# A change to a kernel

A Trainium2 kernel in raw Bass. Each change is traced through the code before it is run; then its result is given, and at the end why.

## The inputs

From the reference program:

~~~python
kernel_name = 'mk_gnn_resnorm_d2_gnn_r8_48f0ff'
~~~

The reference program's inputs, by name, type and shape:

~~~text
x: float32 [6250, 128]
src: int32 [206250]
dst: int32 [206250]
edge_attr_64: float32 [206250, 64]
L0_gnn_W_pre: float32 [320, 128]
L0_gnn_b_pre: float32 [128]
L0_gnn_W_post1: float32 [1664, 128]
L0_gnn_b_post1: float32 [128]
L0_gnn_W_post2: float32 [128, 128]
L0_gnn_b_post2: float32 [128]
L1_gnn_gcn_w: float32 [128, 128]
L1_gnn_gcn_b: float32 [128]
L1_gnn_gat_w: float32 [128, 256]
L1_gnn_att_src: float32 [2, 128]
L1_gnn_att_dst: float32 [2, 128]
L1_gnn_gat_b: float32 [128]
L1_gnn_ln_gamma: float32 [128]
L1_gnn_ln_beta: float32 [128]
~~~

## The kernel

This version passes the check below. Parts that the changes do not touch are left out, as marked.

~~~python
from contextlib import ExitStack
import concourse.bass as bass
from concourse import mybir
F32 = mybir.dt.float32
BF16 = mybir.dt.bfloat16
F16 = mybir.dt.float16
I32 = mybir.dt.int32
ALU = mybir.AluOpType
ACT = mybir.ActivationFunctionType
ds = bass.ds
N = 6250
E = 206250
NP = 6400
NB = NP // 128
CH = 512
NPR = (E + 2 * CH - 1) // (2 * CH)
NCH = 2 * NPR
EP = NCH * CH
COLS = EP // 128
W = 32
# ... lines 21 to 28 left out
WD = 6
DW = 30
DB = WD * DW
# ... lines 32 to 39 left out
KW = 64 + W
GROUPS = [(g * 512, min(512, NP - g * 512)) for g in range((NP + 511) // 512)]
class Entry:
    def __init__(self, i, o):
        self.i, self.o = i, o
    def at(self, n=0):
        return self.i + (self.o + n)
    def slot(self, m):
        return self.o % m
    def uses(self, m, n=0):
        return (self.i + (self.o + m * (1 + n))) // m
    def first(self, m):
        return isinstance(self.i, int) and self.i + self.o < m
def pipeline(eng, T, U, D, stages):
    for i in range(D):
        for lag, f in stages:
            if i >= lag:
                f(Entry(i // U * U, i % U - lag))
    with eng.bass.Fori(D, T, U, engines=bass.OrderedEngineSet([eng.engine])) as i:
        for k in range(U):
            for lag, f in stages:
                f(Entry(i, k - lag))
    for k in range(D):
        for lag, f in stages:
            if k < lag:
                f(Entry(T, k - lag))
class Chain:
    def __init__(self, eng, sem):
        self.eng, self.sem, self.n = eng, sem, 0
# ... lines 69 to 76 left out
def build(nc, d, out, upto=99):
    with ExitStack() as top:
        def sem(name):
            return top.enter_context(nc.semaphore(name))
        def sbt(stack, name, shape, dt=F32):
            return stack.enter_context(nc.sbuf_tensor(name, shape, dt))
# ... lines 83 to 89 left out
        MD = dram("MD", [NCH, 128, 12], I32)
        DF = dram("DF", [EP])
        TBI = dram("TBI", [2 * TP], I32)
        TBF = dram("TBF", [TP], F32)
        X1D = dram("X1D", [NP, 128])
        XS = dram("XS", [NP, 128])
        RPD = dram("RPD", [NP])
        VL = dram("VL", [EP + 384, 2])
        WTD = dram("WTD", [2, NR * 128])
        TAB = dram("TAB", [NP, 130])
        ADT = dram("ADT", [NP, 2])
# ... lines 101 to 104 left out
        tb = sbt(top, "tb", [128, 4 * CH], I32)
        ident = sbt(top, "ident", [128, 128])
# ... lines 107 to 112 left out
        s_sync = sem("s_sync")
        s_pad = sem("s_pad")
        l_gw = sem("l_gw")
        with ExitStack() as ph:
# ... lines 117 to 120 left out
            dn = sbt(ph, "dn", [128, COLS], I32)
            dp = sbt(ph, "dp", [128, COLS], I32)
# ... lines 123 to 127 left out
            mc = sbt(ph, "mc", [128, 3, 128, 12], I32)
            hl = sbt(ph, "hl", [128, 2, CH], I32)
            vo = sbt(ph, "vo", [128, 3, CH, 2])
            vp = sbt(ph, "vp", [128, 6])
            rows = vo[0:1, :, :, :].rearrange("a g c k -> a (g c k)")[:, 0:7 * (NCH + 1)].rearrange("a (r n) -> a r n", r=7)
            rowi = hl[0:1, :, 0:NCH + 1]
            pf = vo[:, 2, 0:NCH, 0]
            tmp = sbt(ph, "tmp", [128, 2, NPR])
            cols = sbt(ph, "cols", [128, 7])
            odd = sbt(ph, "odd", [128, 1], I32)
            tabf = sbt(ph, "tabf", [128, 2, TJ])
            tabi = sbt(ph, "tabi", [128, 2, TJ], I32)
# ... lines 140 to 180 left out
            def _(e):
                e.memset(ident[:, :], 0.0).then_inc(p_c, 1)
                e.wait_ge(p_c, 1)
                e.affine_select(out=ident[:, :], in_=ident[:, :], compare_op=ALU.not_equal, fill=1.0,
# ... lines 185 to 207 left out
                e.dma_start(tb[0:1, 0:2 * TMAX].rearrange("a (k n) -> a k n", k=2), TBI.rearrange("(a k n) -> a k n", a=1, k=2)[:, :, 0:TMAX]).then_inc(p_fin, 16)
# ... lines 209 to 211 left out
            def _(e):
                e.wait_ge(p_in, 48)
                e.wait_ge(p_c, 3)
                for b in range(NB):
# ... lines 216 to 223 left out
                    if b == 0:
                        e.wait_ge(p_rw, 1)
                        for k in range(2):
                            n = (NPR, NCH)[k]
# ... lines 228 to 230 left out
            def _(e):
                for k in range(2):
                    e.dma_start(rowi[0:1, k, 0:NCH],
                                d["lin"][1:1 + EP].rearrange("(a c b) -> a c b", a=1, b=CH)[:, :, k * (CH - 1)],
                                allow_slow_non_contiguous=True).then_inc(p_row, 16)
                def chunks(g):
                    n = min(128, NCH - g * 128)
                    e.dma_start(mc[0:n, g % 3, :, :], d["meta"][g * 128:g * 128 + n, :, :]).then_inc(p_mc[g], 16)
                chunks(0)
                e.dma_start(dn[:, :], d["lin"][1:1 + EP].rearrange("(p t) -> p t", p=128)).then_inc(p_idx, 16)
                e.dma_start(dp[:, :], d["lin"][0:EP].rearrange("(p t) -> p t", p=128)).then_inc(p_idx, 16)
                for g in range(1, 3):
                    chunks(g)
                e.wait_ge(p_c, 3)
                for k in range(8):
                    e.mul(acc[:, 3 + k // 4, k % 4 * 1600:(k % 4 + 1) * 1600], ones[:, 0:1].to_broadcast([128, 1600]), 0.0).then_inc(p_z, 1)
                for b in range(NB):
                    g = b // 5
                    e.wait_ge(p_mm, b + 1)
                    if b % 5 == 0 and g >= 2:
                        e.wait_ge(p_out[g % 2], 32 * (g // 2))
                    e.copy(stg[:, g % 2, b % 5, :], pw[b % 4][:, 0:256]).then_inc(p_ev, 1)
                for g in range(4):
                    n = min(128, NCH - g * 128)
                    e.wait_ge(p_v, g + 1)
                    e.dma_start(VL[g * 128 * CH:(g * 128 + n) * CH, :].rearrange("(c x) k -> c x k", c=n),
                                vo[0:n, g % 3, :, :]).then_inc(p_vo, 16)
                    e.dma_start(MD[g * 128:g * 128 + n, :, :], mc[0:n, g % 3, :, :]).then_inc(p_md, 16)
                    if g == 0:
                        e.wait_ge(p_md, 16)
                        chunks(3)
                e.wait_ge(p_c, 11)
                e.dma_start(VL[EP:EP + 384, :].rearrange("(p k) x -> p (k x)", k=3), vp[:, :]).then_inc(p_vp, 16)
                e.wait_ge(p_vp, 16)
                e.wait_ge(p_vo, 64)
                e.wait_ge(p_md, 64)
            @blk.vector
            def _(e):
                ch = Chain(e, p_d)
                R = lambda k: rows[0:1, k, 0:NCH]
                e.wait_ge(p_row, 32)
                ch(e.tensor_copy(R(1), rowi[0:1, 0, 0:NCH]))
                ch(e.tensor_copy(R(2), rowi[0:1, 1, 0:NCH]))
                ch(e.memset(R(6), 1.0))
                ch.sync()
                ch(e.tensor_tensor(rowi[0:1, 0, 0:NCH], R(2), R(1), ALU.subtract))
                ch.sync()
                ch(e.tensor_scalar(rowi[0:1, 1, 0:NCH], rowi[0:1, 0, 0:NCH], 5, None, ALU.arith_shift_right))
                ch.sync()
                Q = lambda k: rows[0:1, k, 0:NPR]
                ch(e.tensor_tensor(Q(3), rowi[0:1, 1, 0:NCH:2], rowi[0:1, 1, 1:NCH:2], ALU.max))
                ch.sync()
                ch(e.tensor_scalar(Q(4), Q(3), 2.0, 2.0, ALU.mult, ALU.add))
                ch.sync()
                ch(e.tensor_tensor_scan(Q(5), Q(6), Q(4), 0.0, ALU.mult, ALU.add))
# ... lines 286 to 292 stand in the diff
                    ch(e.tensor_scalar(o, o, m, m, ALU.arith_shift_right, ALU.arith_shift_left))
                    ch.sync()
                    ch(e.tensor_scalar(tb[0:1, TK + k:TK + k + 1], o, float(-TLESS), None, ALU.add))
                ch.sync()
                e.engine_nop().then_inc(p_rw, 1)
                e.wait_ge(p_bc, 2)
                e.wait_ge(p_c, 9)
                ch(e.tensor_scalar(cols[:, 4:5], cols[:, 5:6], float(WB0), float(-WB0), ALU.is_ge, ALU.mult))
                ch.sync()
                ch(e.tensor_tensor(nid[:, :], cols[:, 5:6], cols[:, 4:5], ALU.add))
                ch(e.tensor_copy(ob[:, 0, 0:NPR], pb[0][:, 0:NPR]))
                ch(e.tensor_copy(pf[:, :], pb[1][:, 0:NCH]))
                ch(e.tensor_scalar(odd[:, :], odd[:, :], 1, None, ALU.bitwise_and))
                ch.sync()
                ch(e.tensor_copy(cols[:, 6:7], odd[:, :]))
                ch(e.tensor_tensor(tmp[:, 0, 0:NPR], pf[:, 1:NCH:2], pf[:, 0:NCH:2], ALU.subtract))
                ch.sync()
                ch(e.tensor_scalar(tmp[:, 0, 0:NPR], tmp[:, 0, 0:NPR], float(-W // 2), None, ALU.add))
                ch.sync()
                ch(e.scalar_tensor_tensor(ob[:, 1, 0:NPR], tmp[:, 0, 0:NPR], cols[:, 6:7], pf[:, 0:NCH:2],
                                          ALU.mult, ALU.add))
                ch.sync()
                for j in range(TJ):
                    t = tcol[:, j:j + 1]
                    ch(e.tensor_scalar(tmp[:, 0, 0:NPR], ob[:, 0, 0:NPR], t, None, ALU.is_le))
                    ch.sync()
                    ch(e.tensor_reduce(cols[:, 0:1], tmp[:, 0, 0:NPR], mybir.AxisListType.X, ALU.add))
                    ch.sync()
                    ch(e.tensor_scalar(tabf[:, 0, j:j + 1], cols[:, 0:1], -1.0, None, ALU.add))
                    ch.sync()
                    ch(e.tensor_scalar(tmp[:, 0, 0:NPR], iotaC[:, 0:NPR], tabf[:, 0, j:j + 1], None, ALU.is_equal))
                    ch.sync()
                    for k in range(2):
                        ch(e.tensor_tensor(tmp[:, 1, 0:NPR], tmp[:, 0, 0:NPR], ob[:, k, 0:NPR], ALU.mult))
                        ch.sync()
                        ch(e.tensor_reduce(cols[:, 1 + k:2 + k], tmp[:, 1, 0:NPR], mybir.AxisListType.X, ALU.add))
                        ch.sync()
                    ch(e.tensor_tensor(cols[:, 3:4], t, cols[:, 1:2], ALU.subtract))
                    ch.sync()
                    ch(e.tensor_scalar(cols[:, 4:5], cols[:, 3:4], float(W // 2), cols[:, 2:3], ALU.mult, ALU.add))
                    ch(e.tensor_scalar(tabf[:, 0, j:j + 1], tabf[:, 0, j:j + 1], 2.0, cols[:, 6:7], ALU.mult, ALU.add))
                    ch.sync()
                    ch(e.tensor_scalar(tabf[:, 1, j:j + 1], cols[:, 4:5], float(N), None, ALU.min))
                    ch.sync()
                ch.sync()
                e.tensor_copy(tabi[:, :, :], tabf[:, :, :]).then_inc(p_tab, 1)
# ... lines 339 to 346 left out
                for g in range(4):
                    n = min(128, NCH - g * 128)
# ... lines 349 to 376 left out
        if upto < 2:
            return
        phase_n1(nc, d, locals())
        if upto < 3:
            return
        with ExitStack() as mid:
            gw = sbt(mid, "gw", [128, 128])
            gwT = sbt(mid, "gwT", [128, 2, 128])
            at = sbt(mid, "at", [128, 2, 2])
            gb = sbt(mid, "gb", [128, 3, 128])
            phase_sum(nc, d, locals())
            phase_gcn(nc, d, locals())
        if upto < 5:
            return
        phase_gat(nc, d, locals())
        phase_n3(nc, d, locals(), out)
def wait(e, s, v):
    if not isinstance(v, int) or v > 0:
        e.wait_ge(s, v)
def keep(e, regs, j, b):
    e.reg_mov(regs[j.slot(len(regs))], b)
    return b
def kept(e, regs, j):
    return e.snap(regs[j.slot(len(regs))], min_val=0, max_val=N)
def wait_sync(e, s, v, pad):
    e.wait_ge(s, v)
    e.sem_inc(pad, 1)
def load_T(e, tb, k):
    return e.value_load(tb[0:1, TK + k:TK + k + 1], min_val=NCH - TLESS, max_val=TMAX - TLESS) + TLESS
def chunk_of(e, tb, j):
    return e.value_load(tb[0:1, ds(j.at(), 1)], min_val=0, max_val=NCH - 1)
def pair_of(e, tb, j):
    return e.value_load(tb[0:1, ds(j.at(), 1)], min_val=0, max_val=NCH - 2)
def wait_pair(e, s, j, n):
    if j.o % 2 == 0:
        e.wait_ge(s[j.slot(4) // 2], n * j.uses(4))
def base_of(e, tb, j):
    return e.value_load(tb[0:1, ds(j.at() + TMAX, 1)], min_val=0, max_val=N)
def phase_l0(nc, d, v):
    sbt, pst = v["sbt"], v["pst"]
    used = []
    def sem(name):
        used.append(nc.alloc_semaphore(name=name))
        return used[-1]
    acc, baseF, tb = v["acc"], v["baseF"], v["tb"]
# ... lines 422 to 435 stand in the diff
        BS = sbt(ph, "BS", [128, 2, 2, CH])
        SN = sbt(ph, "SN", [128, 2, 2, 128])
        I2 = sbt(ph, "I2", [128, 2, W])
        Z = pst(ph, "Z", [128, CH])
        ET = [pst(ph, f"ET{k}", [128, CH]) for k in range(2)]
        SS = pst(ph, "SS", [128, 512])
        SX = pst(ph, "SX", [128, 512])
        BK = [pst(ph, f"BK{k}", [128, CH]) for k in range(2)]
        TT = pst(ph, "TT", [128, 512])
# ... lines 445 to 456 stand in the diff
        s_d2 = sem("l_d2")
        s_r = sem("l_r")
        s_a1 = sem("l_a1")
        s_p2 = sem("l_p2")
        s_p2t = sem("l_p2t")
        s_e1 = sem("l_e1")
        s_t1 = sem("l_t1")
        s_d3 = sem("l_d3")
        s_p3 = [sem(f"l_p3{a}") for a in range(2)]
        s_a2 = [sem(f"l_a2{a}") for a in range(2)]
        s_sq = sem("l_sq")
        s_p4 = sem("l_p4")
        s_e2 = sem("l_e2")
        s_d4a = sem("l_d4a")
        s_d4b = sem("l_d4b")
        s_i = sem("l_i")
        s_pool = v["s_pool"]
# ... lines 474 to 499 stand in the diff
                for h in range(2):
                    e.dma_start(WB[64:KW, k + h, :], Btab[ds(bases[h], W), :]).then_inc(l_in[r], 16)
                if not j.first(4):
                    wait_sync(e, s_zr, done, s_sync)
                e.dma_start(dstb[64:KW, two, :].rearrange("p a n -> p (a n)"),
                            DF[ds(e0, 2 * CH)].partition_broadcast(W)).then_inc(l_db[r], 16)
            def load_dst(j):
# ... lines 507 to 525 stand in the diff
                                         bass.IndirectOffsetOnAxis(ap=ms[:, k, s:s + 1], axis=0)).then_inc(l_g[k], 16)
            pipeline(e, T, U, D, [(0, gather)])
        @blk.vector
        def _(e):
            e.memset(ST[:, :, :, :], 0.0).then_inc(s_i, 1)
            e.memset(SN[:, :, :, :], 0.0).then_inc(s_i, 1)
            halves = ident[:, :].rearrange("p (a h n) -> p a h n", a=2, h=2)
            e.tensor_tensor(I2[:, :, :], halves[:, :, 0, :], halves[:, :, 1, :], ALU.add).then_inc(s_i, 1)
            e.wait_ge(s_i, 3)
            T = load_T(e, tb, 0)
            def d1(j):
                k = j.slot(4)
                wait_pair(e, l_db, j, 16)
                e.tensor_scalar(ZR[64:KW, k, :], dstb[64:KW, k, :], baseF[64:KW, ds(j.at(), 1)], nid[64:KW, 0:1],
# ... lines 540 to 548 stand in the diff
                if not j.first(4):
                    wait(e, s_p4, j.at(-3))
                e.scalar_tensor_tensor(oh[:, k, :, :], iotaW[:, 0:W].unsqueeze(1).to_broadcast([128, 8, W]),
                                       baseF[:, ds(j.at(), 1)],
                                       md[:, k, :].unsqueeze(2).to_broadcast([128, 8, W]),
                                       ALU.add, ALU.is_equal).then_inc(s_oh, 1)
            def d3(j):
                k, q = j.slot(4), j.slot(2)
                wait(e, s_p2t, j.at(1))
                wait_pair(e, l_m, j, 16)
                if not j.first(1):
                    wait(e, s_d3, j.at())
                e.tensor_tensor_scan(ST[:, q, 0, :], mm2[:, k // 2, 0, ds(k % 2 * CH, CH)], ET[q][:, :], ST[:, 1 - q, 0, CH - 1:CH],
                                     ALU.mult, ALU.max)
                e.tensor_tensor_scan(ST[:, q, 1, :], mm2[:, k // 2, 1, ds(k % 2 * CH, CH)], ET[q][:, :], ST[:, 1 - q, 1, CH - 1:CH],
                                     ALU.max, ALU.min).then_inc(s_d3, 1)
            regs = [e.alloc_register(f"l_base{k}") for k in range(4)]
            def base(j):
                keep(e, regs, j, base_of(e, tb, j))
            def d4(j, S, n, lo, turn, s_out):
                b = kept(e, regs, j)
                wait(e, s_t1, turn)
                if not j.first(1):
                    wait(e, s_out, j.at())
                a = acc[:, lo:lo + n, ds(b, W)]
                e.tensor_tensor(a, a, S, ALU.add).then_inc(s_out, 1)
            def d4a(j):
                d4(j, S1v[j.slot(2)], 3, 0, j.at(1), s_d4a)
            def d4b(j):
                d4(j, S2v[j.slot(2)], 2, 3, j.at(3), s_d4b)
            pipeline(e, T, U, D, [(6, d4a), (8, d4b), (4, base), (2, d2), (0, d1), (3, hot), (4, d3)])
        @blk.scalar
# ... lines 581 to 589 stand in the diff
                k = j.slot(4)
                wait(e, s_oh, j.at(1))
                e.copy(ohb[:, k, :, :], oh[:, k, 0:4, :]).then_inc(s_a1, 1)
            def masks(j):
                if j.o % 2:
                    return
                c = pair_of(e, tb, j)
                r = j.slot(4) // 2
                if not j.first(4):
                    wait(e, s_d3, j.at(-2))
                    e.sem_inc(s_pad, 1)
                e.dma_start(mm2[:, r, :, :], MM[:, ds(c * CH, 2 * CH)].partition_broadcast(128)).then_inc(l_m[r], 16)
            def back(j, a):
                q = j.slot(2)
                wait(e, s_p3[a], j.at(1))
                e.copy(BS[:, q, a, :], BK[a][:, :]).then_inc(s_a2[a], 1)
            def a2a(j):
                back(j, 0)
            def a2b(j):
                back(j, 1)
            def e1(j):
                wait(e, s_p2, j.at(1))
                if j.first(1):
                    e.wait_ge(s_i, 3)
                if not j.first(2):
                    wait(e, s_t1, j.at(-1))
                q = j.slot(2)
                p = slice(2 * q * W, (2 * q + 2) * W)
                e.copy(SN[p, q, :, :], SS[p, 0:256].rearrange("p (a n) -> p a n", a=2)).then_inc(s_e1, 1)
            def e2(j):
                wait(e, s_p4, j.at(1))
                wait(e, s_t1, j.at(1))
                q = j.slot(2)
                p = slice(2 * (1 - q) * W, 2 * (2 - q) * W)
                e.copy(SN[p, q, :, :], SX[p, 0:256].rearrange("p (a n) -> p a n", a=2)).then_inc(s_e2, 1)
            pipeline(e, T, U, D, [(5, e1), (2, a1), (2, masks), (3, half), (5, a2a), (5, a2b), (6, e2)])
        @blk.tensor
        def _(e):
            e.wait_ge(l_we, 64)
            e.wait_ge(s_i, 3)
            T = load_T(e, tb, 0)
            def p1(j):
                q, k = j.slot(2), j.slot(4)
                wait(e, s_zr, j.at(1))
                wait_pair(e, l_in, j, 48)
                if not j.first(1):
                    wait(e, s_d2, j.at())
                for s in range(4):
                    mm = e.matmul(Z[:, s * 128:(s + 1) * 128], ZR[0:KW, k, s * 128:(s + 1) * 128], WB[0:KW, k, :],
                                  start=True, stop=True)
                mm.then_inc(s_p1, 1)
            def p2(j):
# ... lines 642 to 653 stand in the diff
                for a in range(2):
                    t = e.matmul(TT[:, (1 + a) * 2 * W:(2 + a) * 2 * W], SN[:, j.slot(2), a, :],
                                 I2[:, :, :].rearrange("p a n -> p (a n)"), start=True, stop=True)
                return t
            def turn(j):
                wait(e, s_e1, j.at(1))
                wait(e, s_e2, j.at(-1))
                if not j.first(1):
                    wait(e, s_d4a, j.at())
                wait(e, s_d4b, j.at(-2))
                return halves(j)
            def t1(j):
                turn(j)
                wait(e, s_a1, j.at(1))
                for s in range(4):
                    mm = e.matmul(TT[:, W * j.slot(2):W * j.slot(2) + W], onesb[:, :], ohb[:, j.slot(4), s, :], start=(s == 0), stop=(s == 3))
                mm.then_inc(s_t1, 1)
            def t2(j):
                if j.o >= -2:
                    wait(e, s_e2, j.at(1))
                    wait(e, s_d4a, T)
                    wait(e, s_d4b, j.at())
                    halves(j).then_inc(s_t1, 1)
            def p3(j, a):
                q = j.slot(2)
                if a == 0:
                    wait(e, s_d3, j.at(1))
                for s in range(4):
                    mm = e.transpose(BK[a][:, s * 128:(s + 1) * 128], ST[:, q, a, s * 128:(s + 1) * 128], ident[:, :])
                mm.then_inc(s_p3[a], 1)
            def p3a(j):
                p3(j, 0)
            def p3b(j):
                p3(j, 1)
            def p4(j):
                q, k = j.slot(2), j.slot(4)
                wait(e, s_a2[1], j.at(1))
                for s in range(4):
                    r = 2 * (1 - q) + s % 2
                    mm = e.matmul(SX[r * W:(r + 1) * W, 0:256], oh[:, k, 4 + s, :], BS[:, q, :, s * 128:(s + 1) * 128],
                                  start=(s < 2), stop=(s >= 2))
                mm.then_inc(s_p4, 1)
            pipeline(e, T, U, D, [(6, p4), (5, p3a), (5, p3b), (1, p1), (5, t1), (7, t2), (3, p2)])
    recycle(nc, used)
def steps(n, stages, before=None):
    for i in range(n + max(lag for lag, _ in stages)):
        if before is not None and i < n:
            before(i)
        for lag, f in stages:
            if 0 <= i - lag < n:
                f(i - lag)
def recycle(nc, used):
    with nc.Block() as blk:
        @blk.gpsimd
        def _(e):
            for s in used:
                e.sem_clear(s)
    for s in used:
        nc.release_semaphore(s)
def phase_n1(nc, d, v):
    sbt, pst = v["sbt"], v["pst"]
    used = []
    def sem(name):
        used.append(nc.alloc_semaphore(name=name))
        return used[-1]
    acc, ident, ones, dinv = v["acc"], v["ident"], v["ones"], v["dinv"]
    iotaW, nid, RPD = v["iotaW"], v["nid"], v["RPD"]
    X1D, XS, DQ, DEG = v["X1D"], v["XS"], v["DQ"], v["DEG"]
    NG = len(GROUPS)
    with ExitStack() as ph:
# ... lines 724 to 747 left out
        TR = [pst(ph, f"TR{k}", [128, 512]) for k in range(2)]
        XT = pst(ph, "XT", [128, 512])
# ... lines 750 to 770 left out
        s_r = sem("n_r")
# ... lines 772 to 819 left out
        def _(e):
# ... lines 821 to 887 left out
            def ee(g):
# ... lines 889 to 891 left out
                if g >= 2:
                    e.wait_ge(s_r, g - 1)
                ch(e.tensor_tensor(rr[:, g % 2, 0:n], PY[:, 0:n], xb[:, g % 2, 0:n], ALU.add))
                ch.raises(s_e)
            def f1(g):
                _, n, nb = cols(g)
                q = g % 2
                e.wait_ge(s_r, g + 1)
# ... lines 900 to 925 left out
        def _(e):
# ... lines 927 to 937 left out
            def h(g):
# ... lines 939 to 941 left out
                e.activation(hh[:, q, 0:n], hh[:, q, 0:n], ACT.Relu, bias=b1[:, 0:1])
# ... lines 943 to 956 left out
        def _(e):
            e.wait_ge(s_dv, 1)
            e.transpose(DG[:, 0:NB], nm[:, 3, :], ident[0:NB, 0:NB]).then_inc(s_tq, 1)
# ... lines 960 to 968 left out
            def r(g):
# ... lines 970 to 974 left out
                for b in range(nb):
                    mm = e.transpose(TR[q][:, b * 128:(b + 1) * 128], rr[:, q, b * 128:(b + 1) * 128], ident[:, :])
                mm.then_inc(s_r, 1)
            def s(g):
# ... lines 979 to 982 left out
                for b in range(nb):
                    o = c.start + b * 128
                    mm = e.transpose(XT[:, b * 128:(b + 1) * 128], acc[:, 0, o:o + 128], ident[:, :])
                mm.then_inc(s_s, 1)
            def b(g):
# ... lines 988 to 996 left out
                for p, t in ((1, P1[q]), (2, PP[2]), (0, PP[0])):
# ... lines 998 to 1001 left out
                    for k in range(4):
                        mm = e.matmul(t[:, 0:n], w1[:, 1 + 4 * p + k, :], agg[k],
                                      start=(p > 0 and k == 0), stop=(k == 3))
                mm.then_inc(s_b, 1)
            steps(NG, [(3, y), (4, r), (6, s), (1, b)])
    recycle(nc, used)
def phase_sum(nc, d, v):
    sbt, pst = v["sbt"], v["pst"]
    used = []
    def sem(name):
        used.append(nc.alloc_semaphore(name=name))
        return used[-1]
    acc, ident, iotaW = v["acc"], v["ident"], v["iotaW"]
    XS, RPD, VL, WTD, tb, baseF = v["XS"], v["RPD"], v["VL"], v["WTD"], v["tb"], v["baseF"]
    s_sync, s_pool = v["s_sync"], v["s_pool"]
    with ExitStack() as ph:
# ... lines 1018 to 1028 left out
        wi = sbt(ph, "wi", [128, NR], I32)
        jt = sbt(ph, "jt", [1, 4], I32)
        jf = sbt(ph, "jf", [1, 3])
        cf = sbt(ph, "cf", [1, TMAX])
        meta = sbt(ph, "metac", [128, 4, 12], I32)
        G = sbt(ph, "Gc", [128, 4, 4, 128])
        oh = sbt(ph, "ohc", [128, 4, 4, W])
        CP = [pst(ph, f"CP{k}", [128, 512]) for k in range(2)]
        OT = [pst(ph, f"OT{k}", [128, 512]) for k in range(2)]
        S = [pst(ph, f"Sc{k}", [128, 512]) for k in range(2)]
        TV = [pst(ph, f"TV{k}", [128, 512]) for k in range(2)]
        rest = acc[:, 2:5, :].rearrange("p a n -> p (a n)")
        C = [rest[:, k * NB * DB:(k + 1) * NB * DB].rearrange("p (h n) -> p h n", h=NB) for k in range(2)]
        before = rest[:, NB * DB:NB * DB + 4 * NR * RUN]
# ... lines 1043 to 1046 left out
        l_g = [v["sem"](f"c_g{k}") for k in range(4)]
        l_r = v["sem"]("c_r")
# ... lines 1049 to 1070 left out
        def entry0(e):
            return e.value_load(jt[0:1, 0:1], min_val=0, max_val=TMAX - JN - 8)
        def entries(e):
            return e.value_load(jt[0:1, 1:2], min_val=4, max_val=TMAX - JN) + JN
# ... lines 1075 to 1089 left out
        def _(e):
# ... lines 1091 to 1100 left out
            def load(x):
                k = x.slot(4)
                c = e.value_load(tb[0:1, ds(nth(e, j0, x), 1)], min_val=0, max_val=NCH - 1)
                if not x.first(4):
                    wait_sync(e, l_g[k], 64 * x.uses(4, -1), s_sync)
                    wait_sync(e, s_oh, x.at(-3), s_sync)
                e.dma_start(meta[:, k, :], d["meta"][ds(c, 1), :, :].rearrange("a p s -> (a p) s")).then_inc(l_mt[k], 16)
# ... lines 1108 to 1117 left out
        def _(e):
# ... lines 1119 to 1124 left out
            def gather(x):
                k = x.slot(4)
                wait(e, l_mt[k], 16 * x.uses(4))
                if not x.first(4):
                    wait(e, s_mm, x.at(-3))
                e.sem_inc(s_pool, 1)
                for s in range(4):
                    e.indirect_dma_start(G[:, k, s, :], None, XS,
                                         bass.IndirectOffsetOnAxis(ap=meta[:, k, s:s + 1], axis=0)).then_inc(l_g[k], 16)
# ... lines 1134 to 1147 left out
        def _(e):
# ... lines 1149 to 1168 left out
            ch(e.tensor_scalar(cf[:, :], tb[0:1, 0:TMAX], float(CH), jf[:, 1:2], ALU.mult, ALU.is_lt))
# ... lines 1170 to 1174 left out
            ch(e.tensor_tensor(jt[:, 1:2], tb[0:1, TK:TK + 1], jt[:, 0:1], ALU.subtract))
# ... lines 1176 to 1197 left out
            def pair(k, t, w):
                if t == 0:
                    e.tensor_scalar(O1[:, k, t, :], iotaD[:, 0:128], VA[:, 1, t, ds(w, 1)], None, ALU.is_equal)
                return e.tensor_scalar(O2[:, k, t, :], iotaD[:, :], VA[:, 0, t, ds(w, 1)], None, ALU.is_equal)
            def total(at, k, n, added):
                wait(e, s_ap, n)
                wait(e, s_ad, added)
                a = acc[:, 1, ds(at, DB)]
                e.tensor_tensor(a, a, OT[k][:, 0:DB], ALU.add).then_inc(s_ot, 1)
            def onehot(x):
                k = x.slot(4)
                wait(e, l_mt[k], 16 * x.uses(4))
                if not x.first(4):
                    wait(e, s_mm, x.at(-3))
                e.scalar_tensor_tensor(oh[:, k, :, :], iotaW[:, 0:W].unsqueeze(1).to_broadcast([128, 4, W]),
                                       baseF[:, ds(nth(e, j0, x), 1)],
                                       meta[:, k, 4:8].unsqueeze(2).to_broadcast([128, 4, W]),
                                       ALU.add, ALU.is_equal).then_inc(s_oh, 1)
            def add(x):
                b = e.value_load(tb[0:1, ds(nth(e, j0, x) + TMAX, 1)], min_val=0, max_val=N)
                wait(e, s_mm, x.at(1))
                if not x.first(1):
                    wait(e, s_ad, x.at())
                a = acc[:, 1, ds(b, W)]
                e.tensor_tensor(a, a, S[x.slot(2)][:, 0:W], ALU.add).then_inc(s_ad, 1)
            def entry(x):
                onehot(x)
                if not x.first(3):
# ... lines 1226 to 1253 left out
        def _(e):
# ... lines 1255 to 1262 left out
            def apart(w, k):
                wait(e, s_m2, w - 1)
                e.activation(away[:, k % 2, :], iotaD[:, 0:128], ACT.Abs, bias=VA[:, 1, 1, ds(w, 1)], scale=-1.0).then_inc(s_aw, 1)
            def onehot(w, k):
                wait(e, s_aw, w + 1)
                e.activation(O1[:, k % 4, 1, :], away[:, k % 2, :], ACT.Relu, bias=one, scale=-1.0).then_inc(s_m2, 1)
# ... lines 1269 to 1287 left out
        def _(e):
# ... lines 1289 to 1291 left out
            def apply(k, lo, hi):
                for h in range(lo, hi):
                    mm = e.matmul(OT[k][:, 0:DB], acc[:, 0, h * 128:(h + 1) * 128], C[k][:, h, :],
                                  start=(h == 0), stop=(h == NB - 1))
                if hi == NB:
                    mm.then_inc(s_ap, 1)
            def gathered(x):
                k, q = x.slot(4), x.slot(2)
                wait(e, s_oh, x.at(1))
                wait(e, l_g[k], 64 * x.uses(4))
                if not x.first(2):
                    wait(e, s_ad, x.at(-1))
                for s in range(4):
                    m = e.matmul(S[q][:, 0:W], G[:, k, s, :], oh[:, k, s, :], start=(s == 0), stop=(s == 3))
                m.then_inc(s_mm, 1)
            def entry(x):
                if not x.first(2):
                    gathered(Entry(x.i, x.o - 2))
            def block(w0, k0, b, es):
                for j in range(DW):
# ... lines 1312 to 1315 left out
                    for t in range(2):
                        mm = e.matmul(CP[q][:, 0:WD * NB], O1[:, k, t, :], O2[:, k, t, :], start=(t == 0), stop=(t == 1))
                    mm.then_inc(s_pm, 1)
# ... lines 1319 to 1327 left out
            for g in range(NR):
# ... lines 1329 to 1332 left out
                for t in range(2):
                    e.transpose(TV[g % 2][:, t * 128:(t + 1) * 128], vm[:, g, t * 128:(t + 1) * 128], ident[:, :])
                    mm = e.transpose(TV[g % 2][:, 256 + t * 128:256 + (t + 1) * 128],
                                     R[:, g, t * RUN + 1:(t + 1) * RUN:2], ident[:, :])
                mm.then_inc(s_vt, 1)
# ... lines 1338 to 1345 left out
def phase_gcn(nc, d, v):
    sem, sbt, pst = v["sem"], v["sbt"], v["pst"]
    acc, ident, ones, dinv = v["acc"], v["ident"], v["ones"], v["dinv"]
    TAB, ADT = v["TAB"], v["ADT"]
    NG = len(GROUPS)
    with ExitStack() as ph:
        gw, gwT, at, gb, w = v["gw"], v["gwT"], v["at"], v["gb"], v["l_gw"]
# ... lines 1353 to 1361 left out
        Q = [pst(ph, f"Q{k}", [128, 512]) for k in range(2)]
        HT = pst(ph, "HT", [128, 512])
        AB = pst(ph, "AB", [128, 512])
        LR = [pst(ph, f"LR{k}", [128, 512]) for k in range(2)]
        PV = AB[:, 500:504]
# ... lines 1367 to 1390 left out
        def _(e):
            e.wait_ge(w, 112)
            def score_vectors():
                for h in range(2):
                    for k in range(2):
                        mm = e.matmul(PV[:, 2 * k + h:2 * k + h + 1], gwT[:, h, :], at[:, k, h:h + 1], start=True, stop=True)
                mm.then_inc(s_pv, 1)
            def q(g):
# ... lines 1399 to 1401 left out
                for b in range(nb):
                    mm = e.matmul(Q[g % 2][:, b * 128:(b + 1) * 128], acc[:, 1, c.start + b * 128:c.start + (b + 1) * 128],
                                  gw[:, :], start=True, stop=True)
                mm.then_inc(s_q, 1)
            def t(g):
# ... lines 1407 to 1410 left out
                for b in range(nb):
                    mm = e.transpose(HT[:, b * 128:(b + 1) * 128], ts[:, g % 4, b, 0:128], ident[:, :])
                mm.then_inc(s_t, 1)
            def a(g):
# ... lines 1415 to 1422 left out
                for h in range(2):
                    mm = e.matmul(LR[h][0:1, 0:n], vv[:, 2, h:h + 1], acc[:, 1, c], start=True, stop=True)
                mm.then_inc(s_ab, 1)
# ... lines 1426 to 1431 left out
        def _(e):
# ... lines 1433 to 1481 left out
            def first(g):
                f1(g)
                if g == 0:
                    e.wait_ge(s_pv, 1)
                    ch(e.tensor_copy(vv[:, 0:2, :].rearrange("p k h -> p (k h)"), PV[:, :]))
                    ch.sync()
                    ch(e.tensor_tensor(vv[:, 2, :], vv[:, 0, :], vv[:, 1, :], ALU.add))
                    ch.raises(s_vv)
            steps(NG, [(1, f2), (0, first), (3, gg)])
# ... lines 1491 to 1526 left out
def phase_gat(nc, d, v):
    sem, sbt, pst = v["sem"], v["sbt"], v["pst"]
    acc, baseF, tb, iotaW = v["acc"], v["baseF"], v["tb"], v["iotaW"]
    ident, ones, TAB, ADT = v["ident"], v["ones"], v["TAB"], v["ADT"]
    with ExitStack() as ph:
        meta = sbt(ph, "metat", [128, 8, 12], I32)
        G = sbt(ph, "Gt", [128, 8, 4, 130])
# ... lines 1534 to 1549 left out
        MT = [pst(ph, f"MT{k}", [128, CH]) for k in range(2)]
        LT = pst(ph, "LT", [128, 512])
        NL = pst(ph, "NL", [128, 512])
        PT = [pst(ph, f"PT{k}", [128, CH]) for k in range(2)]
        SR = [pst(ph, f"SR{k}", [128, 512]) for k in range(2)]
        l_mt = [sem(f"g_mt{k}") for k in range(4)]
        l_g = [sem(f"g_g{k}") for k in range(8)]
# ... lines 1557 to 1581 left out
        s_sync = v["s_sync"]
        blk = ph.enter_context(nc.Block())
        U, D = 8, 8
        @blk.sync
        def _(e):
            T = load_T(e, tb, 1)
            def load(j):
# ... lines 1589 to 1591 left out
                c = pair_of(e, tb, j)
                bases = base_of(e, tb, j), base_of(e, tb, Entry(j.i, j.o + 1))
                if not j.first(8):
                    wait_sync(e, s_a1, j.at(-6), s_sync)
                    wait_sync(e, s_lt0, j.at(-6), s_sync)
                e.dma_start(meta[:, k:k + 2, :], d["meta"][ds(c, 2), :, :].rearrange("a p s -> p a s")).then_inc(l_mt[k // 2], 16)
                for h in range(2):
                    e.dma_start(ad[:, k + h, :], ADT[ds(bases[h], W), :].rearrange("(a n) h -> a (n h)", a=1).to_broadcast([2, 2 * W])).then_inc(l_mt[k // 2], 16)
            pipeline(e, T, U, D, [(0, load)])
        @blk.gpsimd
        def _(e):
            T = load_T(e, tb, 1)
            def gather(j):
                k = j.slot(8)
                if j.o % 2 == 0:
                    wait(e, l_mt[k // 2], 48 * j.uses(8))
                if not j.first(8):
                    wait(e, s_t5, j.at(-7))
                e.sem_inc(s_pool, 1)
                for s in range(4):
                    e.indirect_dma_start(G[:, k, s, :], None, TAB,
                                         bass.IndirectOffsetOnAxis(ap=meta[:, k, s:s + 1], axis=0)).then_inc(l_g[k], 16)
            pipeline(e, T, U, D, [(0, gather)])
        @blk.vector
        def _(e):
            e.memset(neg[:, :], -1.0).then_inc(s_i, 1)
            e.tensor_tensor(i2[:, :], ident[:, 0:2 * W], ident[:, 2 * W:4 * W], ALU.add).then_inc(s_i, 1)
            T = load_T(e, tb, 1)
            base = {}
            regs = [e.alloc_register(f"g_base{k}") for k in range(8)]
            L = lambda b: acc[0:1, 3:5, ds(b, W)]
            UD = lambda b: ((slice(0, 128), acc[:, 1:3, ds(b, W)], 0), (slice(32, 33), acc[32:33, 3:5, ds(b, W)], 4 * W))
            sr = lambda j, p, o: SR[j.slot(2)][p, o:o + 2 * W].rearrange("p (n h) -> p h n", h=2)
            def window(j):
                q = j.slot(2)
                e.tensor_scalar(iob[:, q, :], iotaW[:, 0:W], baseF[:, ds(j.at(), 1)], None, ALU.add).then_inc(s_iob, 1)
            def outside(j):
                k, q = j.slot(8), j.slot(2)
                if j.o % 2 == 0:
                    wait(e, l_mt[k // 2], 48 * j.uses(8))
                wait(e, s_iob, j.at(1))
                e.tensor_tensor(neq[:, q, :, :], iob[:, q:q + 1, :].to_broadcast([128, 4, W]),
                                meta[:, k, 4:8].unsqueeze(2).to_broadcast([128, 4, W]),
                                ALU.not_equal).then_inc(s_nq, 1)
            def masked(j):
                k, q = j.slot(8), j.slot(2)
                wait(e, l_g[k], 64 * j.uses(8))
                wait(e, s_nq, j.at(1))
                for h in range(2):
                    i = e.scalar_tensor_tensor(M[:, q, :, :, h], neq[:, q, :, :], -BIG,
                                               G[:, k, :, 128 + h:129 + h].to_broadcast([128, 4, W]),
# ... lines 1643 to 1656 left out
            def new_max(j):
                q = j.slot(2)
                base[0] = keep(e, regs, j, base_of(e, tb, j))
                wait(e, s_t2, j.at(1))
                if not j.first(1):
# ... lines 1662 to 1676 left out
            def rescale(j):
                base[1] = kept(e, regs, j)
                wait(e, s_t5, j.at(1))
                if not j.first(1):
# ... lines 1681 to 1689 left out
            pipeline(e, T, U, D, [(1, window), (3, leak), (1, outside), (2, highest), (1, masked), (2, score),
                                  (7, rescale), (2, leak_score), (7, add), (3, new_max), (3, step_max)])
        @blk.scalar
        def _(e):
            T = load_T(e, tb, 1)
            def a1(j):
                k, q = j.slot(8), j.slot(2)
                wait(e, s_mx, j.at(1))
                if not j.first(2):
# ... lines 1699 to 1703 left out
            def keep_max(j):
                b = base_of(e, tb, j)
                e.copy(acc[0:1, 3:5, ds(b, W)], ln[:, j.slot(2), 0, :].rearrange("p (n h) -> p h n", h=2)).then_inc(s_st, 1)
# ... lines 1707 to 1718 left out
            pipeline(e, T, U, D, [(5, a4), (4, a3), (2, a1), (3, a2), (3, keep_max)])
        @blk.tensor
        def _(e):
            e.wait_ge(s_i, 2)
            T = load_T(e, tb, 1)
            def t1(j):
                q = j.slot(2)
                wait(e, s_m, j.at(1))
                if not j.first(2):
                    wait(e, s_a1, j.at(-1))
                for s in range(2):
                    m = e.transpose(MT[q][:, s * 128:(s + 1) * 128],
                                    M[:, q, 2 * s:2 * s + 2, :, :].rearrange("p s n h -> p (s n h)"), ident[:, :])
                m.then_inc(s_t1, 1)
            def t2(j):
                wait(e, s_lt, j.at(1))
                e.transpose(LT[0:1, 0:4 * W], lt[:, j.slot(2), 2:3], ident[:, :]).then_inc(s_t2, 1)
# ... lines 1736 to 1739 left out
            def t4(j):
                q = j.slot(2)
                wait(e, s_ex, j.at(1))
                for s in range(2):
                    m = e.transpose(PT[q][:, s * 128:(s + 1) * 128], EX[:, q, s * 128:(s + 1) * 128], ident[:, :])
                m.then_inc(s_t4, 1)
            def t5(j):
                k, q = j.slot(8), j.slot(2)
                wait(e, s_p, j.at(1))
                if not j.first(2):
# ... lines 1750 to 1753 left out
                for s in range(4):
                    m = e.matmul(SR[q][:, 0:2 * W], G[:, k, s, 0:128], P[:, q, s * 2 * W:(s + 1) * 2 * W],
                                 start=(s == 0), stop=(s == 3))
                m.then_inc(s_t5, 1)
            pipeline(e, T, U, D, [(6, t5), (4, t4), (1, t1), (3, t3), (2, t2)])
def phase_n3(nc, d, v, out):
    sem, sbt, pst = v["sem"], v["sbt"], v["pst"]
    acc, ident, X1D = v["acc"], v["ident"], v["X1D"]
    NG, NB, R = len(GROUPS), NP // 128, 3
    with ExitStack() as ph:
# ... lines 1764 to 1830 left out
        def _(e):
            e.wait_ge(s_den, 32)
            e.transpose(DN[:, 0:2 * NB], dt[:, :], ident[0:2 * NB, 0:2 * NB]).then_inc(s_td, 1)
            e.wait_ge(w, 64)
            def mm(g):
# ... lines 1836 to 1846 left out
            steps(NG, [(0, mm)])
# ... lines 1848 to 1949 left out
def lay_out(x, src, dst, edge_attr_64, np):
# ... lines 1951 to 1955 left out
    chunks = lambda a: a.reshape(NCH, 4, 128)
    a = {
        "xT": np.concatenate([np.asarray(x).T, np.zeros((128, NP - N), np.float32)], axis=1),
        "lin": lin,
        "meta": np.concatenate([chunks(x).transpose(0, 2, 1) for x in (src, dst, lin[2:])], axis=2),
        "eft": np.concatenate([np.asarray(edge_attr_64).T, np.zeros((64, pad), np.float32)], axis=1),
    }
    return a
def arrays_of(np, i):
# ... lines 1965 to 1975 left out
    a["gatwT"] = g("L1_gnn_gat_w").T
    a["atts"] = g("L1_gnn_att_src").T
    a["attd"] = g("L1_gnn_att_dst").T
# ... lines 1979 to 1996 left out
~~~

## The check

Each version is built for the chip and then run in the instruction-level simulator with its race detector on. The run must end, and the outputs must be finite and agree with the reference within bounds. A version can fail by a data race, a semaphore race, a deadlock, NaN or inf, wrong values, a read of memory that it has not written, or a refusal by the build. The simulator fills memory that was never written with NaN and refuses most reads of bytes that still belong to an earlier tile.

## Change 1, to the kernel above

~~~diff
--- before.py
+++ after.py
@@ -286,7 +286,7 @@
                 ch.sync()
                 ch(e.tensor_tensor(Q(0), Q(5), Q(4), ALU.subtract))
                 ch.sync()
-                for k, m in ((0, 2), (1, 3)):
+                for k, m in ((0, 3), (1, 3)):
                     o = rowi[0:1, 0, k:k + 1]
                     ch(e.tensor_scalar(o, rows[0:1, 5, NPR - 1:NPR], float(2 ** m - 1), None, ALU.add))
                     ch.sync()
@@ -422,14 +422,14 @@
     ident, iotaW, nid, onesb = v["ident"], v["iotaW"], v["nid"], v["onesb"]
     Atab, Btab, MM, MD, DF = v["Atab"], v["Btab"], v["MM"], v["MD"], v["DF"]
     with ExitStack() as ph:
-        ms = sbt(ph, "ms", [128, 4, 4], I32)
+        ms = sbt(ph, "ms", [128, 8, 4], I32)
         md = sbt(ph, "md", [128, 4, 8], I32)
         ZR = sbt(ph, "ZR", [128, 4, CH])
         WB = sbt(ph, "WB", [128, 4, 128])
         dstb = tb[:, :].bitcast(F32).rearrange("p (a n) -> p a n", a=4)
         mm2 = sbt(ph, "mm2", [128, 2, 2, 2 * CH], BF16)
-        G = sbt(ph, "G", [128, 4, 4, 128])
-        EE = sbt(ph, "EE", [128, 4, 2, CH])
+        G = sbt(ph, "G", [128, 8, 4, 128])
+        EE = sbt(ph, "EE", [128, 2, 2, CH])
         oh = sbt(ph, "oh", [128, 4, 8, W])
         ohb = sbt(ph, "ohb", [128, 4, 4, W], BF16)
         ST = sbt(ph, "ST", [128, 2, 2, CH])
@@ -445,12 +445,12 @@
         S1v = [TT[:, q * W:q * W + 6 * W].rearrange("p (a n) -> p a n", a=3)[:, :, 0:W] for q in range(2)]
         S2v = [TT[:, (3 - q) * W:(7 - q) * W].rearrange("p (a n) -> p a n", a=2)[:, :, 0:W] for q in range(2)]
         l_we = sem("l_we")
-        l_ms = [sem(f"l_ms{k}") for k in range(2)]
+        l_ms = [sem(f"l_ms{k}") for k in range(4)]
         l_md = [sem(f"l_md{k}") for k in range(2)]
         l_in = [sem(f"l_in{k}") for k in range(2)]
         l_db = [sem(f"l_db{k}") for k in range(2)]
         l_m = [sem(f"l_m{k}") for k in range(2)]
-        l_g = [v["sem"](f"l_g{k}") for k in range(4)]
+        l_g = [v["sem"](f"l_g{k}") for k in range(8)]
         s_zr = sem("l_zr")
         s_oh = sem("l_oh")
         s_p1 = sem("l_p1")
@@ -474,26 +474,31 @@
         s_pad = v["s_pad"]
         s_sync = v["s_sync"]
         blk = ph.enter_context(nc.Block())
-        U, D = 4, 8
+        U, D = 8, 8
         @blk.sync
         def _(e):
             for k in range(4):
                 e.dma_start(WB[0:64, k, :], d["wpre"][256:320, :]).then_inc(l_we, 16)
             T = load_T(e, tb, 0)
-            regs = [e.alloc_register(f"l_chunk{k}") for k in range(4)]
+            regs = [e.alloc_register(f"l_chunk{k}") for k in range(8)]
+            def load_src(j):
+                if j.o % 2:
+                    return
+                k = j.slot(8)
+                c = keep(e, regs, j, pair_of(e, tb, j))
+                if not j.first(8):
+                    wait_sync(e, l_g[k], 64 * j.uses(8, -1), s_sync)
+                    wait_sync(e, l_g[k + 1], 64 * j.uses(8, -1), s_sync)
+                e.dma_start(ms[:, k:k + 2, :], d["meta"][ds(c, 2), :, 0:4].rearrange("a p s -> p a s")).then_inc(l_ms[k // 2], 16)
             def loads(j):
                 if j.o % 2:
                     return
                 o = Entry(j.i, j.o + 1)
-                c = keep(e, regs, j, pair_of(e, tb, j))
+                c = e.snap(regs[j.slot(8)], min_val=0, max_val=NCH - 2)
                 bases = base_of(e, tb, j), base_of(e, tb, o)
                 k, e0, done = j.slot(4), c * CH, j.at(-2)
                 r = k // 2
                 two = slice(k, k + 2)
-                if not j.first(4):
-                    wait_sync(e, l_g[k], 64 * j.uses(4, -1), s_sync)
-                    wait_sync(e, l_g[k + 1], 64 * j.uses(4, -1), s_sync)
-                e.dma_start(ms[:, two, :], d["meta"][ds(c, 2), :, 0:4].rearrange("a p s -> p a s")).then_inc(l_ms[r], 16)
                 if not j.first(4):
                     wait_sync(e, s_p1, done, s_sync)
                 e.dma_start(ZR[0:64, two, :].rearrange("p a n -> p (a n)"), d["eft"][:, ds(e0, 2 * CH)]).then_inc(l_in[r], 16)
@@ -507,19 +512,20 @@
                 if j.o % 2:
                     return
                 k = j.slot(4)
-                c = e.snap(regs[k], min_val=0, max_val=NCH - 2)
+                c = e.snap(regs[j.slot(8)], min_val=0, max_val=NCH - 2)
                 if not j.first(4):
                     wait_sync(e, s_oh, j.at(-2), s_sync)
                 e.dma_start(md[:, k:k + 2, :], MD[ds(c, 2), :, 4:12].rearrange("a p s -> p a s")).then_inc(l_md[k // 2], 16)
-            pipeline(e, T, U, D, [(0, loads), (2, load_dst)])
+            pipeline(e, T, U, D, [(0, load_src), (4, loads), (6, load_dst)])
         @blk.gpsimd
         def _(e):
             T = load_T(e, tb, 0)
             def gather(j):
-                k = j.slot(4)
-                wait_pair(e, l_ms, j, 16)
-                if not j.first(4):
-                    wait(e, s_d2, j.at(-3))
+                k = j.slot(8)
+                if j.o % 2 == 0:
+                    e.wait_ge(l_ms[k // 2], 16 * j.uses(8))
+                if not j.first(8):
+                    wait(e, s_r, j.at(-7))
                 e.sem_inc(s_pool, 1)
                 for s in range(4):
                     e.indirect_dma_start(G[:, k, s, :], None, Atab,
@@ -540,9 +546,9 @@
                                 ALU.subtract, ALU.is_equal).then_inc(s_zr, 1)
             def d2(j):
                 wait(e, s_p1, j.at(1))
-                wait(e, l_g[j.slot(4)], 64 * j.uses(4))
-                e.tensor_tensor(EE[:, j.slot(4), 1, :], Z[:, :],
-                                G[:, j.slot(4), :, :].rearrange("p s f -> p (s f)"), ALU.add).then_inc(s_d2, 1)
+                wait(e, l_g[j.slot(8)], 64 * j.uses(8))
+                g = G[:, j.slot(8), :, :].rearrange("p s f -> p (s f)")
+                e.tensor_tensor(g, Z[:, :], g, ALU.add).then_inc(s_d2, 1)
             def hot(j):
                 k = j.slot(4)
                 wait_pair(e, l_md, j, 16)
@@ -581,9 +587,11 @@
         def _(e):
             T = load_T(e, tb, 0)
             def a1(j):
-                q = j.slot(4)
+                q = j.slot(2)
                 wait(e, s_d2, j.at(1))
-                e.activation(EE[:, q, 0, :], EE[:, q, 1, :], ACT.Relu).then_inc(s_r, 1)
+                if not j.first(2):
+                    wait(e, s_p2, j.at(-1))
+                e.activation(EE[:, q, 0, :], G[:, j.slot(8), :, :].rearrange("p s f -> p (s f)"), ACT.Relu).then_inc(s_r, 1)
                 wait(e, s_r, j.at(1))
                 e.activation(EE[:, q, 1, :], EE[:, q, 0, :], ACT.Square).then_inc(s_sq, 1)
             def half(j):
@@ -642,12 +650,12 @@
                 q, k = j.slot(2), j.slot(4)
                 wait(e, s_sq, j.at(1))
                 for s in range(4):
-                    mm = e.transpose(ET[q][:, s * 128:(s + 1) * 128], EE[:, k, 0, s * 128:(s + 1) * 128], ident[:, :])
+                    mm = e.transpose(ET[q][:, s * 128:(s + 1) * 128], EE[:, q, 0, s * 128:(s + 1) * 128], ident[:, :])
                 mm.then_inc(s_p2t, 1)
                 wait(e, s_oh, j.at(1))
                 for s in range(4):
                     r = 2 * q + s % 2
-                    mm = e.matmul(SS[r * W:(r + 1) * W, 0:256], oh[:, k, s, :], EE[:, k, :, s * 128:(s + 1) * 128],
+                    mm = e.matmul(SS[r * W:(r + 1) * W, 0:256], oh[:, k, s, :], EE[:, q, :, s * 128:(s + 1) * 128],
                                   start=(s < 2), stop=(s >= 2))
                 mm.then_inc(s_p2, 1)
             def halves(j):
~~~

### Trace

1. Hunks in order.
 - Entry-count rounding: count 0 goes from a multiple of 4 to a multiple of 8 (`tb[TK]`).
 - Buffers: `ms` 4→8 slots, `G` 4→8, `EE` 4→2.
 - Semaphores: `l_ms` 2→4, `l_g` 4→8.
 - `U` 4→8 for every engine of `phase_l0`.
 - Sync: `load_src` split off at lag 0; `loads` moves to lag 4, `load_dst` to lag 6; `regs` 4→8.
 - Pool: `gather` uses slot(8), and its wait moves from `s_d2` to `s_r`.
 - Vector: `d2` works in place in `G`.
 - Scalar: `a1` uses slot(2), reads `G`, and gains a wait on `s_p2`.
 - Tensor: `p2` reads `EE[:, q, ...]`.

2. Rounding. Both counts start from `rows[0:1, 5, NPR - 1:NPR]`, and count 1 already used m = 3, so count 0 now equals a value the tables already held. `pipeline` needs T to be a multiple of U: `Fori(D, T, U)` starts at 8 in steps of 8, and T is now a multiple of 8. `load_T` gives at least NCH: NPR = (206250+1023)//1024 = 202, so NCH = 404 and T is at least 404.

3. Space. `G` grows by 4·4·128·4 = 8192 bytes per partition, `EE` shrinks by 2·2·512·4 = 8192, and `ms` grows by 64. The net is +64 bytes. The total cannot be formed, because allocations are left out.

4. Sync. `load_src(j)` at tick j writes `regs[j.slot(8)]`; `loads(j)` reads it at tick j+4 and `load_dst(j)` at j+6; the next write is at tick j+8. Lags 4 and 6 are even, so the `j.o % 2` parity holds. Does `load_dst` misbehave for entry 2, which first runs inside the `Fori`? There i = 8, o = -6, `first(4)` is false, and `wait_sync(e, s_oh, j.at(-2), s_sync)` waits for 8-8 = 0, which is met at once. For `load_src(8)`, `uses(8, -1)` = 1, so `l_g[0]` and `l_g[1]` must reach 64: the first gathers out of those `ms` slots have finished.

5. Gather. `gather(8)` waits `s_r` ≥ 1, the Relu of entry 0, which is the last reader of `G[:, 0]`. That Relu itself waited on `s_d2`, so the in-place write of `d2(0)` is also behind it. `l_ms[k // 2]` is awaited on the even entry, and Pool issues the odd entry after it; the load covers both slots.

6. `d2`. One input is `Z` in PSUM and the other is `G` in SBUF, with the output on exactly the same elements as the `G` input. The Trainium skill allows VectorE one PSUM tensor input, so the operands are legal. `l_g[j.slot(8)]` ≥ 64·uses(8) orders the gather first.

7. `EE` with two slots. `a1(2)` overwrites `EE[:, 0]`, last read by `p2(0)`. It waits `s_p2` ≥ 1, and that increment sits on the last matmul of `p2(0)`; the Trainium skill states matmuls complete in program order, so the transposes are done too. Can this added wait close a cycle? `a1(t-2)` at scalar tick t needs `p2(t-4)` at tensor tick t-1, which needs `a1(t-4)` from scalar tick t-2 and `hot(t-4)` from vector tick t-1. Before it in that tick, `t1(t-6)` needs `e1(t-6)` from scalar tick t-1. All lie behind, so this wait alone makes no cycle.

8. Which code depends on U other than through slots? The unchanged `t2` tests the raw offset: `if j.o >= -2:`. It stands in the tensor pipeline at `(7, t2)`. The offset is `i % U - lag` in the prologue and `k - lag` in the loop.
 - Before, U = 4: prologue i = 7 gives 3-7 = -4; the loop's k = 0..3 gives -7..-4. The body never ran there. The epilogue, k = 0..6, gives -7..-1, so only k = 5 and 6 ran it, for entries T-2 and T-1.
 - After, U = 8: prologue i = 7 gives `Entry(0, 7 - 7)`, so o = 0, and the test is true for entry 0. In the loop k = 5, 6, 7 give -2, -1, 0, also true.

9. Follow prologue tick 7 on the tensor queue. The order is `p4(1)`, `p3a(2)`, `p3b(2)`, `p1(6)`, `t1(2)`, `t2(0)`, then `p2(4)`. `t2(0)` issues `wait(e, s_e2, j.at(1))`, that is 1, which `e2(0)` can meet. Next comes `wait(e, s_d4a, T)`. T is a loaded value, not an int, so `wait` always emits the `wait_ge`, for at least 404.

10. What can `s_d4a` reach at that point? `d4` increments it once per entry after `wait(e, s_t1, turn)` with turn = j+1. The tensor queue has issued `t1(0)`, `t1(1)`, `t1(2)`, so `s_t1` is 3. `d4a(0..2)` can run, bringing `s_d4a` to 3; `d4a(3)` needs `s_t1` ≥ 4, which comes only from `t1(3)` at tensor tick 8, behind the blocked wait in the same instruction stream. Is there another increment of `s_d4a`? The printed lines show only `d4`'s `s_out`, called once with `s_d4a`. Nothing else lifts it to 404.

11. The other engines then drain to their own waits: vector stops in `d4a(3)`, scalar in `a1(5)` for want of `p2(3)` or shortly after, sync and Pool behind those. No engine finishes the block.

12. Weighing. The new slots and waits in steps 4 to 7 are ordered. The stall in steps 8 to 10 is certain on every schedule and comes before any output is written. Nothing seen earlier is a race or an illegal operand. The forecast is a deadlock, at `wait(e, s_d4a, T)` reached in the prologue's eighth tick.

Verdict before the run: it deadlocks (chance of passing: 2 in 100).

### Result

The version deadlocked.

~~~text
DeadlockException: Deadlock detected!
simulate(): machine quiescent with 39 timeline(s) still parked — deadlock:
  core 0 I-1322: parked on SemWait { wait: SyncWait { sync_type: semaphore, id: 152, ant_name: Some("l_p1"), wait_mode: sem_ge_reg, wait_value: None, wait_reg: Some("SP_SP_pipeline_fori_973_i_snap_976") }, receive_overhead_ns: 0 }
  core 0 I-15991: parked on SemWait { wait: SyncWait { sync_type: semaphore, id: 157, ant_name: Some("l_p2t"), wait_mode: sem_ge_reg, wait_value: None, wait_reg: Some("DVE_tmp_1983") }, receive_overhead_ns: 11 }
  core 0 I-1750: parked on SemWait { wait: SyncWait { sync_type: semaphore, id: 154, ant_name: Some("l_r"), wait_mode: sem_ge_reg, wait_value: None, wait_reg: Some("Pool_tmp_1747") }, receive_overhead_ns: 8 }
  core 0 I-2904: parked on SemWait { wait: SyncWait { sync_type: semaphore, id: 156, ant_name: Some("l_p2"), wait_mode: sem_ge_reg, wait_value: None, wait_reg: Some("Activation_tmp_2901") }, receive_overhead_ns: 8 }
  core 0 I-3404: parked on SemWait { wait: SyncWait { sync_type: semaphore, id: 168, ant_name: Some("l_d4a"), wait_mode: sem_ge_reg, wait_value: None, wait_reg: Some("PE_tmp_3401") }, receive_overhead_ns: 29 }
[cut]
~~~

## Trying a fix

Steps 8 to 10 found this fault. The message's PE timeline, I-3404, is parked on `l_d4a`, the name of `s_d4a`, against a register: the wait for `T` in `t2(0)`. The DVE park on `l_p2t`, Activation on `l_p2`, Pool on `l_r` and SP on `l_p1` follow from it; the message is cut there.

~~~diff
--- before.py
+++ after.py
@@ -678,5 +678,5 @@
                 mm.then_inc(s_t1, 1)
             def t2(j):
-                if j.o >= -2:
+                if j.i is T and j.o >= -2:
                     wait(e, s_e2, j.at(1))
                     wait(e, s_d4a, T)
~~~

Only the epilogue passes `T` itself as the entry's base, so `t2` again runs only for k = 5 and 6, entries T-2 and T-1, after every `t1`. `U = 8` and all new slots stay. Memory and semaphore counts do not change. The hidden risk is the deeper gather and two-slot `EE`, whose printed waits order reuse, and left-out users of the larger count 0, including part of `phase_sum`. A pass is likely. Chance of passing: 89 in 100.

The patched version passed the check.

The run confirms that the guard removes the stall and that the rest of the change passes with it. The patched version was not run on a chip. The patch cures the fault, adds no wait and gives up nothing: `t2` again acts only for entries T-2 and T-1. The forecast's remark on left-out users of count 0 was a guess. No other printed stage tests the raw offset against a lag in this way.

## Why change 1 failed

The deciding rule comes from the code: an in-order queue must not wait for a count that its own later work has to produce. With `U` = 4 the loop's offsets for `t2` ended at -4, so `if j.o >= -2:` held only in the epilogue, where every `t1` was already issued. A chip would hang too, which the Trainium skill's page on debugging hangs lists as an unsatisfiable semaphore wait (not run).

The trace in hindsight. Steps 8 to 10 decided it, and they recount correctly, except that step 10's "comes only from `t1(3)`" overlooks `t2`'s own `halves(j).then_inc(s_t1, 1)`; that increment stands behind the same wait, so the conclusion holds.

Step 11 is false on Vector, and on Scalar only its "or shortly after" saves it. "vector stops in `d4a(3)`": tick 8 comes first, where `d3(4)` needs `s_p2t` of 5 and only `p2(0)` to `p2(3)` have issued, giving 4. "scalar in `a1(5)` for want of `p2(3)`": `p2(3)` issues at tensor tick 6, so `a1(5)` gets its `s_p2` of 4; the wait that is never met is that of `a1(6)`, which needs 5.

The first result shows no stall earlier than this one, and the patched version's pass settles the doubts about slots, the in-place `d2` and the added `s_p2` wait in the simulator.

To carry over. When the unroll factor of a software pipeline changes, recompute the range of every raw offset test such as `j.o >= -2` for prologue, loop and epilogue; a test that marked only the epilogue may become true earlier.
